# A change to a kernel

A Trainium2 kernel in raw Bass. Each change is traced through the code before it is run; then its result is given, and at the end why.

## The inputs

From the reference program:

~~~python
kernel_name = 'mk_prb_d1_jaxref_r4_59cea6'
~~~

The reference program's inputs, by name, type and shape:

~~~text
L0_attn_x: float32 [2, 2048, 512]
L0_attn_q1_w: float32 [512, 512]
L0_attn_k1_w: float32 [512, 512]
L0_attn_q2_w: float32 [512, 512]
L0_attn_k2_w: float32 [512, 512]
L0_attn_v_w: float32 [512, 512]
L0_attn_o_w: float32 [512, 512]
L0_attn_lambda_param: float32 [16]
L0_ffn_Wr: float32 [512, 32]
L0_ffn_Wg: float32 [32, 512, 352]
L0_ffn_Wu: float32 [32, 512, 352]
L0_ffn_Wd: float32 [32, 352, 512]
L0_ffn_Wsg: float32 [512, 1408]
L0_ffn_Wsu: float32 [512, 1408]
L0_ffn_Wsd: float32 [1408, 512]
L0_ffn_Wse: float32 [512, 1]
~~~

## The kernel

This version passes the check below. Parts that the changes do not touch are left out, as marked.

~~~python
from contextlib import ExitStack
import concourse.bass as bass
from concourse import mybir
ALU = mybir.AluOpType
ACT = mybir.ActivationFunctionType
F32 = mybir.dt.float32
F32R = mybir.dt.float32r
BF16 = mybir.dt.bfloat16
I32 = mybir.dt.int32
U32 = mybir.dt.uint32
AX_X = mybir.AxisListType.X
P = 128
B, S, D = 2, 2048, 512
H, DH = 16, 32
T = B * S
KT = D // P
BLK = 512
NBLK = T // BLK
BPB = S // BLK
TPB = BLK // P
HEADS = B * H
ITERS = HEADS * BPB
E, TOPK, CAP = 32, 4, 64
F, FS = 352, 1408
FN = -(-F // P)
F0 = [min(f * P, F - P) for f in range(FN)]
FPAD = FN * P - F
FSN = FS // P
ROW = D + 16
C_TOK, C_W, C_E = D, D + 1, D + 1 + TOPK
LN_EPS = 1e-5
FAR = 1.0e6
Q_SCALE = float(DH) ** -0.5
NG = 4 * KT
NGV = NG + TPB
def allocators(nc, ctx, stage):
    def sb(name, shape, dt=F32):
        return ctx.enter_context(nc.sbuf_tensor(f"{stage}_{name}", shape, dt))
    def ps(name, shape, dt=F32):
        return ctx.enter_context(nc.psum_tensor(f"{stage}_{name}", shape, dt))
    def sem(name):
        return ctx.enter_context(nc.semaphore(f"{stage}_{name}"))
    return sb, ps, sem
def stand(eng, passed):
    eng.sem_inc(passed, 1)
def linker(eng, order, per_round):
    done = [0]
    def link(ins, i):
        done[0] = done[0] % per_round + 1
        ins.then_inc(order, 1)
        eng.wait_ge(order, i * per_round + done[0])
    return link
def project(nc, x, w_dram, wr_dram, xe, xnt_d, qd, kd, vd, gate_d):
    with ExitStack() as ctx:
        sb, ps, sem = allocators(nc, ctx, "project")
        passed = sem("passed")
        NW = 5
        w = sb("w", [P, NW, KT, D])
        wr = sb("wr", [P, KT, E + 1])
        xin = sb("xin", [P, TPB, D])
        xn = sb("xn", [P, TPB, ROW])
        xnT = sb("xnT", [P, KT, BLK])
        ident = sb("ident", [P, P])
        before = sb("before", [P, P], BF16)
        ones = sb("ones", [P, P], BF16)
        e_iota = sb("e_iota", [P, E])
# ... lines 67 to 85 left out
        gate = sb("gate", [P, NBLK * TPB])
# ... lines 87 to 96 left out
        hi = sb("hi", [P, 2, BLK], F32R)
        lo = sb("lo", [P, 2, BLK], F32R)
        vout = sb("vout", [P, 2, D])
        p_turn = [ps(f"p_turn{j}", [P, KT, P]) for j in range(2)]
        p_proj = [ps(f"p_proj{j}", [P, BLK]) for j in range(4)]
        p_lg = ps("p_lg", [P, TPB, P])
        p_pos = ps("p_pos", [P, TPB, P])
        weights_in, consts, iotas, blank_ready, blank_out = map(sem, ("weights_in", "consts", "iotas", "blank_ready", "blank_out"))
        x_free, x_in, eps_ready, var_ready, std_ready = map(sem, ("x_free", "x_in", "eps_ready", "var_ready", "std_ready"))
        xn_ready, turned, xnT_ready, xnT_out, logits = map(sem, ("xn_ready", "turned", "xnT_ready", "xnT_out", "logits"))
        top_ready, ex_ready, mask_ready, pos_ready, idx_ready = map(sem, ("top_ready", "ex_ready", "mask_ready", "pos_ready", "idx_ready"))
        sent, proj_done, hi_ready, lo_ready, v_ready = map(sem, ("sent", "proj_done", "hi_ready", "lo_ready", "v_ready"))
# ... lines 109 to 112 left out
        @block.sync
        def _(sp):
            for n in range(NW):
                sp.dma_start(w[:, n, :, :], w_dram[n].rearrange("(k p) n -> p k n", p=P)).then_inc(weights_in, 16)
            sp.dma_start(wr[:, :, :], wr_dram.rearrange("(k p) n -> p k n", p=P)).then_inc(weights_in, 16)
            with sp.Fori(0, B) as b:
                with sp.Fori(0, BPB) as c:
                    blk = b * BPB + c
                    for n in range(NG):
                        m, ft = n // KT, n % KT
                        for part, stage, ready in ((0, hi, hi_ready), (1, lo, lo_ready)):
                            sp.wait_ge(ready, blk * NG + n + 1)
                            src = stage[:, n % 2, :].bitcast(F32)
                            if m % 2 == 0:
# ... lines 127 to 143 left out
        def _(pool):
# ... lines 145 to 169 left out
            with pool.Fori(0, NBLK) as i:
                pool.wait_ge(x_free, i + 1)
                pool.dma_start(xin[:, :, :], x[bass.ds(i * BLK, BLK), :].rearrange("(t p) d -> p t d", p=P)).then_inc(x_in, 16)
                pool.wait_ge(idx_ready, i + 1)
                stand(pool, passed)
                for t in range(TPB):
                    for k in range(TOPK):
                        pool.indirect_dma_start(xe, bass.IndirectOffsetOnAxis(idx[:, t, k:k + 1], 0), xn[:, t, :], None,
                                                bounds_check=E * CAP - 1, oob_is_err=False).then_inc(sent, 16)
            pool.wait_ge(sent, NBLK * TPB * TOPK * 16)
        @block.tensor
        def _(pe):
            pe.wait_ge(consts, 5)
            pe.wait_ge(weights_in, (NW + 1) * 16)
            with pe.Fori(0, NBLK) as i:
                pe.wait_ge(xn_ready, i + 1)
                for t in range(TPB):
                    if t >= 2:
                        pe.wait_ge(xnT_ready, i * TPB + t - 1)
                    for k in range(KT):
                        last = pe.transpose(p_turn[t % 2][:, k, :], xn[:, t, k * P:(k + 1) * P], ident[:, :])
                    last.then_inc(turned, 1)
                pe.wait_ge(xnT_ready, i * TPB + TPB)
                for t in range(TPB):
                    for k in range(KT):
                        last = pe.matmul(p_lg[:, t, 0:E + 1], xnT[:, k, t * P:(t + 1) * P], wr[:, k, :],
                                         start=(k == 0), stop=(k == KT - 1))
                last.then_inc(logits, 1)
                for n in range(NGV):
                    if n >= 4:
                        pe.wait_ge(lo_ready, i * NG + n - 3)
                    for k in range(KT):
                        if n < NG:
                            lhs, rhs = w[:, n // KT, k, (n % KT) * P:(n % KT + 1) * P], xnT[:, k, :]
                        else:
                            lhs, rhs = xnT[:, k, (n - NG) * P:(n - NG + 1) * P], w[:, 4, k, :]
                        last = pe.matmul(p_proj[n % 4][:, :], lhs, rhs, start=(k == 0), stop=(k == KT - 1))
                    last.then_inc(proj_done, 1)
                    if n == 5:
                        pe.wait_ge(mask_ready, i + 1)
                        for t in range(TPB):
                            pe.matmul(p_pos[:, t, 0:E], before[:, :], mask[:, t, :], start=True, stop=False)
                            for t2 in range(t):
                                pe.matmul(p_pos[:, t, 0:E], ones[:, :], mask[:, t2, :], start=False, stop=False)
                            last = pe.matmul(p_pos[:, t, 0:E], ones[:, :], carry_b[:, :], start=False, stop=True)
                        last.then_inc(pos_ready, 1)
        @block.scalar
        def _(act):
            act.sem_inc(out_slot[0], 32)
            act.sem_inc(out_slot[1], 32)
            act.sem_inc(v_slot[0], 16)
            act.sem_inc(v_slot[1], 16)
            act.sem_inc(xnT_out, 16)
            def std_of(i):
                act.wait_ge(var_ready, i + 1)
                act.activation(std[:, :], mv[:, :, 1], ACT.Sqrt, bias=eps[:, 0:1]).then_inc(std_ready, 1)
            def a_block(i, more):
                for t in range(TPB):
                    act.wait_ge(turned, i * TPB + t + 1)
                    if t == 0:
                        act.wait_ge(xnT_out, i * 16 + 16)
                    act.activation(xnT[:, :, t * P:(t + 1) * P], p_turn[t % 2][:, :, :], ACT.Copy).then_inc(xnT_ready, 1)
                act.wait_ge(xnT_ready, i * TPB + TPB)
                act.dma_start(xnt_d[bass.ds(i, 1), :, :, :].rearrange("o p k t -> (o p) k t"), xnT[:, :, :]).then_inc(xnT_out, 16)
                act.wait_ge(top_ready, i + 1)
                for t in range(TPB):
                    act.activation(ex[:, t, :], top[:, t, 0:TOPK], ACT.Exp, bias=ntop[:, t:t + 1],
                                   accum_out=exs[:, t:t + 1]).then_inc(ex_ready, 1)
                act.activation(se_e[:, :], lg[:, :, E], ACT.Exp, scale=-1.0).then_inc(ex_ready, 1)
                for n in range(NGV):
                    act.wait_ge(proj_done, i * NGV + n + 1)
                    if n < NG:
                        act.wait_ge(out_slot[n % 2], (i * (NG // 2) + n // 2) * 32 + 32)
                        act.activation(hi[:, n % 2, :], p_proj[n % 4][:, :], ACT.Copy,
                                       scale=Q_SCALE if (n // KT) % 2 == 0 else 1.0).then_inc(hi_ready, 1)
                    else:
                        v = n - NG
                        act.wait_ge(v_slot[v % 2], (i * (TPB // 2) + v // 2) * 16 + 16)
                        act.activation(vout[:, v % 2, :], p_proj[n % 4][:, :], ACT.Copy).then_inc(v_ready, 1)
                    if more and n == 9:
                        std_of(i + 1)
            act.wait_ge(eps_ready, 2)
            std_of(0)
            with act.Fori(0, NBLK - 1) as i:
                a_block(i, True)
            a_block(NBLK - 1, False)
            act.wait_ge(xnT_out, NBLK * 16 + 16)
        @block.vector
        def _(dve):
            dve.memset(eps[:, :], LN_EPS).then_inc(eps_ready, 1)
# ... lines 260 to 265 left out
            def norm(i):
                dve.wait_ge(x_in, i * 16 + 16)
                for t in range(TPB):
                    nlink(dve.bn_stats(stats[:, t, :], xin[:, t, :]), i)
                stand(dve, passed)
                for t in range(TPB):
                    last = dve.bn_aggr(mv[:, t, :], stats[:, t, :])
                last.then_inc(var_ready, 1)
                dve.wait_ge(std_ready, i + 1)
                nlink(dve.reciprocal(rstd[:, :], std[:, :]), i)
                dve.wait_ge(var_ready, i + 1)
                if not isinstance(i, int) or i:
                    dve.wait_ge(sent, i * (TPB * TOPK * 16))
                for t in range(TPB):
                    last = dve.tensor_scalar(xn[:, t, 0:D], xin[:, t, :], mv[:, t, 0:1], rstd[:, t:t + 1], ALU.subtract, ALU.mult)
                last.then_inc(xn_ready, 1)
                dve.tensor_copy(xn[:, :, C_TOK], tok_f[:, :]).then_inc(x_free, 1)
            def route(i):
                dve.wait_ge(logits, i + 1)
                rlink(dve.tensor_copy(lg[:, :, :], p_lg[:, :, 0:E + 1]), i)
                stand(dve, passed)
                for t in range(TPB):
                    last = dve.max(top[:, t, :], lg[:, t, 0:E])
                rlink(last, i)
                stand(dve, passed)
                for t in range(TPB):
                    last = dve.max_index(topi[:, t, :], top[:, t, :], lg[:, t, 0:E])
                rlink(last, i)
                dve.tensor_scalar(ntop[:, :], top[:, :, 0], -1.0, None, ALU.mult).then_inc(top_ready, 1)
                rlink(dve.tensor_copy(xn[:, :, C_E:C_E + TOPK], topi[:, :, 0:TOPK]), i)
                rlink(dve.tensor_tensor(eq[:, :, :, :],
                                        e_iota[:, :].rearrange("p (a b e) -> p a b e", a=1, b=1).broadcast_to([P, TPB, TOPK, E]),
                                        xn[:, :, C_E:C_E + TOPK].rearrange("p t (k a) -> p t k a", a=1).broadcast_to([P, TPB, TOPK, E]),
                                        ALU.is_equal), i)
                with nc.allow_low_precision(reason="0 or 1"):
                    rlink(dve.tensor_reduce(mask[:, :, :], eq[:, :, :, :].rearrange("p t k e -> p t e k"), AX_X, ALU.add), i)
                dve.tensor_reduce(blk_n[:, :], mask[:, :, :].rearrange("p t e -> p e t"), AX_X, ALU.add).then_inc(mask_ready, 1)
                dve.wait_ge(ex_ready, i * (TPB + 1) + TPB + 1)
                rlink(dve.reciprocal(exr[:, :], exs[:, :]), i)
                rlink(dve.tensor_tensor(xn[:, :, C_W:C_W + TOPK], ex[:, :, :],
                                        exr[:, :].rearrange("p (t a) -> p t a", a=1).broadcast_to([P, TPB, TOPK]), ALU.mult), i)
                rlink(dve.tensor_scalar(se_e[:, :], se_e[:, :], 1.0, None, ALU.add), i)
                dve.reciprocal(gate[:, bass.ds(i * TPB, TPB)], se_e[:, :]).then_inc(gate_ready, 1)
# ... lines 309 to 323 left out
            def split(i, ns):
                for n in ns:
                    dve.wait_ge(hi_ready, i * NG + n + 1)
                    dve.scalar_tensor_tensor(lo[:, n % 2, :], p_proj[n % 4][:, :], Q_SCALE if (n // KT) % 2 == 0 else 1.0,
                                             hi[:, n % 2, :].bitcast(F32), ALU.mult, ALU.subtract).then_inc(lo_ready, 1)
            def v_block(i, more):
                route(i)
                split(i, range(0, 6))
                place(i)
                split(i, range(6, 9))
                if more:
                    norm(i + 1)
                split(i, range(9, NG))
            norm(0)
            with dve.Fori(0, NBLK - 1) as i:
                v_block(i, True)
            v_block(NBLK - 1, False)
            dve.wait_ge(idx_ready, NBLK)
HALF = S // 2
TILES = ITERS * TPB
PAIRS = TILES // 2
HUGE = 3.0e38
TURN, MEET, MET, LEAVE = 3, 5, 6, 7
DVE_READS = [(t, 0) for t in range(0, TPB, 2)]
ACT_READS = [(t, n) for t in range(TPB) for n in range(4) if (t, n) not in DVE_READS]
# ... lines 349 to 353 left out
def attend(nc, qd, kd, vd, lam, od):
    with ExitStack() as ctx:
        sb, ps, sem = allocators(nc, ctx, "attend")
        passed = sem("passed")
# ... lines 358 to 519 left out
        def _(act):
            def read(i, t, n):
                act.wait_ge(turned, (i * 4 + t) * 4 + n + 1)
                act.activation(aT[t // 2][:, 4 * n:4 * n + 4, (t % 2) * P:(t % 2 + 1) * P], p_t[n % 2][:, :, :], ACT.Copy)\
                   .then_inc(read_act, 1)
            def exp(i, t, m):
                act.wait_ge(lifted, (i * 4 + t) * 4 + 2 * m + 2)
                act.activation(p[t][m][:, :], p[t][m][:, :], ACT.Exp, bias=nmax[:, t, m:m + 1], scale=-1.0,
                               accum_out=sums[:, t, m:m + 1]).then_inc(expd, 1)
            def step(i, t):
                here, last, old, met = (tile_of(i, t, b) for b in (0, 1, TURN, MET))
                if last:
                    exp(*last, 1)
                if old:
                    if (old[1], 0) in ACT_READS:
                        read(*old, 0)
                    read(*old, 1)
                if here:
                    exp(i, t, 0)
                if old:
                    read(*old, 2)
                    read(*old, 3)
                if t % 2 == 0 and met:
                    act.wait_ge(av_done, met[0] * 2 + met[1] // 2 + 1)
                    act.activation(o_sb[:, :], p_o[:, :], ACT.Copy).then_inc(o_read, 1)
            act.sem_inc(o_read, 1)
            run(act, step)
# ... lines 547 to 599 left out
        def _(pool):
# ... lines 601 to 613 left out
            def scale(i, h, t):
# ... lines 615 to 624 left out
                pool.wait_ge(coefs, 3 * n + 3)
                pool.tensor_tensor(p[t][0][:, g1], p[t][0][:, g1], p[t][1][:, g1], ALU.add).then_inc(scaled, 1)
                pool.tensor_tensor(p[t][1][:, g23], p[t][1][:, g23], coef[:, 0:1].broadcast_to([P, HALF]), ALU.mult).then_inc(scaled, 1)
            with pool.Fori(0, B) as b:
                with pool.Fori(0, H) as h:
# ... lines 630 to 632 left out
def shared(nc, xnt_d, gate_d, wsg, wsu, wsd, acc):
    with ExitStack() as ctx:
        sb, ps, sem = allocators(nc, ctx, "shared")
        wg = sb("wg", [P, KT, FS])
        wu = sb("wu", [P, KT, FS])
        wd = sb("wd", [P, FSN, D])
        gate = sb("gate3", [P, NBLK * TPB])
        gcol = sb("gcol", [P, TPB])
        xT = sb("xT", [P, KT, BLK])
        th = sb("th", [P, 2, BLK])
        gg = sb("gg", [P, 2, BLK])
        hT = sb("hT", [P, FSN, BLK])
        y = sb("y", [P, 2, D])
        zero = sb("zero", [CAP, D])
        p_g = [ps(f"p_g{j}", [P, BLK]) for j in range(2)]
        p_u = [ps(f"p_u{j}", [P, BLK]) for j in range(2)]
        p_y = [ps(f"p_y{j}", [P, D]) for j in range(2)]
        wg_in, wu_in, wd_in, gate_in, x_in, zeroed, zero_out = map(
            sem, ("wg_in", "wu_in", "wd_in", "gate_in", "xT_in", "zeroed", "zero_out"))
        g_done, u_done, th_ready, gg_ready, h_ready, y_done, gcol_ready, y_ready = map(
            sem, ("g_done", "u_done", "th_ready", "gg_ready", "h_ready", "y_done", "gcol_ready", "y_ready"))
        y_slot = [sem(f"y_slot{j}") for j in range(2)]
        block = ctx.enter_context(nc.Block())
        @block.sync
        def _(sp):
            def load(i):
                sp.dma_start(xT[:, :, :], xnt_d[bass.ds(i, 1), :, :, :].rearrange("o p k t -> (o p) k t")).then_inc(x_in, 16)
            def store(i):
                for t in range(TPB):
                    sp.wait_ge(y_ready, i * TPB + t + 3)
                    sp.dma_start(acc[bass.ds(i * BLK + t * P, P), :], y[:, t % 2, :]).then_inc(y_slot[t % 2], 16)
            sp.dma_start(wg[:, :, :], wsg.rearrange("(k p) n -> p k n", p=P)).then_inc(wg_in, 16)
            sp.dma_start(wu[:, :, :], wsu.rearrange("(k p) n -> p k n", p=P)).then_inc(wu_in, 16)
            load(0)
            sp.dma_start(wd[:, :, :], wsd.rearrange("(k p) n -> p k n", p=P)).then_inc(wd_in, 16)
            sp.dma_start(gate[:, :], gate_d).then_inc(gate_in, 16)
            sp.wait_ge(zeroed, 1)
            sp.dma_start(acc[T:T + CAP, :], zero[:, :]).then_inc(zero_out, 16)
            with sp.Fori(1, NBLK) as i:
                sp.wait_ge(u_done, i * FSN)
                load(i)
                store(i - 1)
            store(NBLK - 1)
            sp.wait_ge(zero_out, 16)
            for j in range(2):
                sp.wait_ge(y_slot[j], NBLK * TPB // 2 * 16 + 16)
        @block.gpsimd
        def _(pool):
            pool.memset(zero[:, :], 0.0).then_inc(zeroed, 1)
        @block.tensor
        def _(pe):
            pe.wait_ge(wg_in, 16)
            pe.wait_ge(wu_in, 16)
            pe.wait_ge(wd_in, 16)
            with pe.Fori(0, NBLK) as i:
                pe.wait_ge(x_in, i * 16 + 16)
                for f in range(FSN):
                    if f >= 2:
                        pe.wait_ge(h_ready, i * FSN + f - 1)
                    for w, p, done in ((wg, p_g, g_done), (wu, p_u, u_done)):
                        for k in range(KT):
                            last = pe.matmul(p[f % 2][:, :], w[:, k, f * P:(f + 1) * P], xT[:, k, :], start=(k == 0), stop=(k == KT - 1))
                        last.then_inc(done, 1)
                pe.wait_ge(h_ready, i * FSN + FSN)
                for t in range(TPB):
                    pe.wait_ge(y_ready, i * TPB + t + 1)
                    for f in range(FSN):
                        last = pe.matmul(p_y[t % 2][:, :], hT[:, f, t * P:(t + 1) * P], wd[:, f, :], start=(f == 0), stop=(f == FSN - 1))
                    last.then_inc(y_done, 1)
        @block.scalar
        def _(act):
            act.sem_inc(y_ready, 2)
            act.sem_inc(y_slot[0], 16)
            act.sem_inc(y_slot[1], 16)
            with act.Fori(0, NBLK) as i:
                for f in range(FSN):
                    act.wait_ge(g_done, i * FSN + f + 1)
                    act.activation(th[:, f % 2, :], p_g[f % 2][:, :], ACT.Tanh, scale=0.5).then_inc(th_ready, 1)
                act.wait_ge(gcol_ready, i + 1)
                for t in range(TPB):
                    act.wait_ge(y_done, i * TPB + t + 1)
                    act.wait_ge(y_slot[t % 2], (i * 2 + t // 2) * 16 + 16)
                    act.activation(y[:, t % 2, :], p_y[t % 2][:, :], ACT.Copy, scale=gcol[:, t:t + 1]).then_inc(y_ready, 1)
        @block.vector
        def _(dve):
            dve.wait_ge(gate_in, 16)
            with dve.Fori(0, NBLK) as i:
                for f in range(FSN):
                    dve.wait_ge(th_ready, i * FSN + f + 1)
                    dve.scalar_tensor_tensor(gg[:, f % 2, :], th[:, f % 2, :], 1.0, p_g[f % 2][:, :], ALU.add, ALU.mult)\
                       .then_inc(gg_ready, 1)
                    dve.wait_ge(gg_ready, i * FSN + f + 1)
                    dve.wait_ge(u_done, i * FSN + f + 1)
                    dve.scalar_tensor_tensor(hT[:, f, :], gg[:, f % 2, :], 0.5, p_u[f % 2][:, :], ALU.mult, ALU.mult)\
                       .then_inc(h_ready, 1)
                dve.wait_ge(y_ready, i * TPB + 2)
                dve.tensor_copy(gcol[:, :], gate[:, bass.ds(i * TPB, TPB)]).then_inc(gcol_ready, 1)
def experts(nc, xe, wge, wue, wde, acc):
    with ExitStack() as ctx:
        sb, ps, sem = allocators(nc, ctx, "experts")
        passed = sem("passed")
        wg = [sb(f"ewg{j}", [P, KT, F]) for j in range(2)]
        wu = [sb(f"ewu{j}", [P, KT, F]) for j in range(2)]
        wd = [sb(f"ewd{j}", [P, FN, D]) for j in range(2)]
        rows = [sb(f"rows{j}", [CAP, ROW]) for j in range(2)]
        xT = sb("exT", [P, KT, CAP])
        th = sb("eth", [P, FN, CAP])
        gg = sb("egg", [P, FN, CAP])
        hT = [sb(f"ehT{j}", [P, FN, CAP]) for j in range(2)]
# ... lines 742 to 748 left out
        p_g = ps("ep_g", [P, FN, CAP])
        p_u = ps("ep_u", [P, FN, CAP])
        p_y = [ps(f"ep_y{j}", [CAP, D]) for j in range(2)]
        rows_in = [sem(f"rows_in{j}") for j in range(2)]
        gu_in = [sem(f"gu_in{j}") for j in range(2)]
        wd_in = [sem(f"wd_in{j}") for j in range(2)]
        consts4, iota4, xturned, xT_ready, g_done, u_done, th_ready, gg_ready, h_ready = map(
            sem, ("consts4", "iota4", "xturned", "exT_ready", "eg_done", "eu_done", "eth_ready", "egg_ready", "eh_ready"))
        y_done, ye_ready, w_ready, added, tok_ready = map(sem, ("ey_done", "ye_ready", "w_ready", "added", "tok_ready"))
# ... lines 758 to 760 left out
            def load(e, j, first=True):
                if not first:
                    sp.wait_ge(xturned, e - 1)
                    stand(sp, passed)
                    sp.wait_ge(tok_ready, e)
                    stand(sp, passed)
                sp.dma_start(rows[j][:, :], xe[bass.ds(e * CAP, CAP), :]).then_inc(rows_in[j], 16)
                if not first:
                    sp.wait_ge(u_done, e - 1)
                    stand(sp, passed)
                for w, dram in ((wg, wge), (wu, wue)):
                    sp.dma_start(w[j][:, :, :], dram[bass.ds(e, 1), :, :].rearrange("o (k p) f -> p (o k) f", p=P)).then_inc(gu_in[j], 16)
# ... lines 773 to 792 left out
        def _(pool):
            pool.memset(ident[:, :], 0.0).then_inc(iota4, 1)
            for j in range(2):
                pool.memset(wd[j][0:FPAD, 2, :], 0.0).then_inc(consts4, 1)
            pool.wait_ge(iota4, 1)
            pool.affine_select(out=ident[:, :], in_=ident[:, :], compare_op=ALU.not_equal, fill=1.0, base=0,
                               pattern=[[-1, P]], channel_multiplier=1).then_inc(consts4, 1)
            def add(r):
                for j in range(2):
                    e = r * 2 + j
                    pool.wait_ge(ye_ready, e + 3)
                    if not isinstance(e, int) or e:
                        pool.wait_ge(added, e * 16)
                    stand(pool, passed)
                    pool.indirect_dma_start(acc, bass.IndirectOffsetOnAxis(tok[j][:, :], 0), ye[j][:, :], None,
                                            bounds_check=T + CAP - 1, oob_is_err=True, compute_op=ALU.add).then_inc(added, 16)
            add(0)
            with pool.Fori(1, E // 2) as r:
                add(r)
            pool.wait_ge(added, E * 16)
# ... lines 813 to 858 left out
            def copy_x(e):
                act.wait_ge(xturned, e + 1)
                act.activation(xT[:, :, :], p_x[:, :, 0:CAP], ACT.Copy).then_inc(xT_ready, 1)
# ... lines 862 to 889 left out
        def _(dve):
            dve.memset(now[:, :], 0.0).then_inc(tok_ready, 1)
            def pair(r):
                for j in range(2):
                    e = r * 2 + j
                    dve.wait_ge(th_ready, e + 1)
                    dve.scalar_tensor_tensor(gg[:, :, :], th[:, :, :], 1.0, p_g[:, :, :], ALU.add, ALU.mult).then_inc(gg_ready, 1)
                    dve.wait_ge(gg_ready, e + 1)
                    dve.wait_ge(u_done, e + 1)
                    dve.scalar_tensor_tensor(hT[j][:, :, :], gg[:, :, :], 0.5, p_u[:, :, :], ALU.mult, ALU.mult).then_inc(h_ready, 1)
                    dve.wait_ge(rows_in[j], r * 16 + 16)
                    dve.wait_ge(tok_ready, e + 1)
                    dve.wait_ge(ye_ready, e + 1)
                    if not isinstance(r, int):
                        dve.wait_ge(added, e * 16 - 16)
                    dve.scalar_tensor_tensor(mine[:, :], rows[j][:, C_E:C_E + TOPK], now[:, 0:1], rows[j][:, C_W:C_W + TOPK],
                                             ALU.is_equal, ALU.mult, accum_out=weight[j][:, 0:1]).then_inc(w_ready, 1)
                    dve.wait_ge(w_ready, e * 2 + 1)
                    dve.tensor_copy(tok[j][:, :], rows[j][:, C_TOK:C_TOK + 1]).then_inc(w_ready, 1)
                    dve.wait_ge(w_ready, e * 2 + 2)
                    dve.tensor_scalar(now[:, :], now[:, :], 1.0, None, ALU.add).then_inc(tok_ready, 1)
            pair(0)
            with dve.Fori(1, E // 2) as r:
                pair(r)
def finish(nc, x, od, wo_dram, acc, out):
    with ExitStack() as ctx:
        sb, ps, sem = allocators(nc, ctx, "finish")
# ... lines 917 to 923 left out
        p_y = [ps(f"op_y{j}", [P, D]) for j in range(2)]
        wo_in, consts5, iota5, turned, aT_ready, y_done, xf, done = map(
            sem, ("wo_in", "consts5", "iota5", "oturned", "oaT_ready", "oy_done", "xf", "odone"))
# ... lines 927 to 929 left out
        LOADS = (TPB + 2) * 16
        @block.sync
        def _(sp):
            sp.dma_start(wo[:, :, :], wo_dram.rearrange("(k p) n -> p k n", p=P)).then_inc(wo_in, 16)
            for j in range(2):
                sp.sem_inc(stored[j], 16)
            with sp.Fori(0, B) as b:
                with sp.Fori(0, BPB // 2) as r:
                    for j in range(2):
                        c = r * 2 + j
                        i = b * BPB + c
                        sp.wait_ge(stored[j], (b * (BPB // 2) + r) * 16 + 16)
                        for t in range(TPB):
                            src = od[bass.ds(b, 1), :, bass.ds(c, 1), :, t, :].rearrange("b h c p d -> p (b c h) d")
                            sp.dma_start(a[j][:, t, :].rearrange("p (h d) -> p h d", h=H), src).then_inc(blk_in[j], 16)
                        sp.dma_start(xs[j][:, :, :], x[bass.ds(i * BLK, BLK), :].rearrange("(t p) d -> p t d", p=P)).then_inc(blk_in[j], 16)
                        sp.dma_start(ff[j][:, :, :], acc[bass.ds(i * BLK, BLK), :].rearrange("(t p) d -> p t d", p=P)).then_inc(blk_in[j], 16)
        @block.gpsimd
        def _(pool):
            pool.memset(ident[:, :], 0.0).then_inc(iota5, 1)
            pool.wait_ge(iota5, 1)
            pool.affine_select(out=ident[:, :], in_=ident[:, :], compare_op=ALU.not_equal, fill=1.0, base=0,
                               pattern=[[-1, P]], channel_multiplier=1).then_inc(consts5, 1)
        @block.tensor
        def _(pe):
            def turn(n, j, t):
                for k in range(KT):
                    last = pe.transpose(p_t[t % 2][:, k, :], a[j][:, t, k * P:(k + 1) * P], ident[:, :])
                last.then_inc(turned, 1)
            pe.wait_ge(consts5, 1)
            pe.wait_ge(wo_in, 16)
            with pe.Fori(0, NBLK // 2) as r:
                for j in range(2):
                    pe.wait_ge(blk_in[j], r * LOADS + LOADS)
                    for t in range(TPB):
                        n = (r * 2 + j) * TPB + t
                        turn(n, j, t)
                        pe.wait_ge(aT_ready, n + 1)
                        pe.wait_ge(done, n + 1)
                        for k in range(KT):
                            last = pe.matmul(p_y[t % 2][:, :], aT[t % 2][:, k, :], wo[:, k, :], start=(k == 0), stop=(k == KT - 1))
                        last.then_inc(y_done, 1)
        @block.scalar
        def _(act):
            with act.Fori(0, NBLK // 2) as r:
                for j in range(2):
                    for t in range(TPB):
                        act.wait_ge(turned, (r * 2 + j) * TPB + t + 1)
                        act.activation(aT[t % 2][:, :, :], p_t[t % 2][:, :, :], ACT.Copy).then_inc(aT_ready, 1)
                    act.wait_ge(done, (r * 2 + j) * TPB + TPB + 2)
                    act.dma_start(out[bass.ds((r * 2 + j) * BLK, BLK), :].rearrange("(t p) d -> p t d", p=P), xs[j][:, :, :]).then_inc(stored[j], 16)
            for j in range(2):
                act.wait_ge(stored[j], NBLK // 2 * 16 + 16)
        @block.vector
        def _(dve):
            dve.sem_inc(done, 2)
            with dve.Fori(0, NBLK // 2) as r:
                for j in range(2):
                    dve.wait_ge(blk_in[j], r * LOADS + LOADS)
                    for t in range(TPB):
                        n = (r * 2 + j) * TPB + t
                        dve.tensor_tensor(xs[j][:, t, :], xs[j][:, t, :], ff[j][:, t, :], ALU.add).then_inc(xf, 1)
                        dve.wait_ge(xf, n + 1)
                        dve.wait_ge(y_done, n + 1)
                        dve.tensor_tensor(xs[j][:, t, :], p_y[t % 2][:, :], xs[j][:, t, :], ALU.add).then_inc(done, 1)
def build(nc, x, wq1, wk1, wq2, wk2, wv, wo, lam, wr, wge, wue, wde, wsg, wsu, wsd, out):
    def dram(name, shape):
        return nc.dram_tensor(name, shape, F32, kind="Internal").ap()
    xe = dram("xe", [E * CAP, ROW])
    xnt_d = dram("xnt_d", [NBLK, P, KT, BLK])
    qd = dram("qd", [B, H, BPB, 2 * DH, 2, BLK])
    kd = dram("kd", [B, H, 2 * DH, 2, S])
    vd = dram("vd", [B, H, P, S // P, DH])
    gate_d = dram("gate_d", [P, NBLK * TPB])
    od = dram("od", [B, H, BPB, P, TPB, DH])
    acc = dram("acc", [T + CAP, D])
# ... lines 1006 to 1011 left out
def kernel(**inputs):
# ... lines 1013 to 1026 left out
    args = [nc.dram_tensor(f"in_{n}", v.shape, F32, kind="ExternalInput").ap() for n, v in arrays.items()]
    out = nc.dram_tensor("out", [T, D], F32, kind="ExternalOutput").ap()
# ... lines 1029 to 1032 left out
~~~

## The check

Each version is built for the chip and then run in the instruction-level simulator with its race detector on. The run must end, and the outputs must be finite and agree with the reference within bounds. A version can fail by a data race, a semaphore race, a deadlock, NaN or inf, wrong values, a read of memory that it has not written, or a refusal by the build. The simulator fills memory that was never written with NaN and refuses most reads of bytes that still belong to an earlier tile.

## Change 1, to the kernel above

~~~diff
--- before.py
+++ after.py
@@ -31,6 +31,9 @@
 LN_EPS = 1e-5
 FAR = 1.0e6
 Q_SCALE = float(DH) ** -0.5
+SBLK = 256
+NSB = T // SBLK
+TPS = SBLK // P
 NG = 4 * KT
 NGV = NG + TPB
 def allocators(nc, ctx, stage):
@@ -41,6 +44,10 @@
     def sem(name):
         return ctx.enter_context(nc.semaphore(f"{stage}_{name}"))
     return sb, ps, sem
+def products(pe, out, a, b, first, last):
+    pe.matmul(out, a[0], b[0], start=first, stop=False)
+    pe.matmul(out, a[1], b[0], start=False, stop=False)
+    return pe.matmul(out, a[0], b[1], start=False, stop=last)
 def stand(eng, passed):
     eng.sem_inc(passed, 1)
 def linker(eng, order, per_round):
@@ -55,11 +62,13 @@
         sb, ps, sem = allocators(nc, ctx, "project")
         passed = sem("passed")
         NW = 5
-        w = sb("w", [P, NW, KT, D])
+        w = [sb(f"w_{part}", [P, NW, KT, D], F32R) for part in ("hi", "lo")]
+        w_raw = [sb(f"w_raw{j}", [P, KT, D]) for j in range(2)]
         wr = sb("wr", [P, KT, E + 1])
         xin = sb("xin", [P, TPB, D])
         xn = sb("xn", [P, TPB, ROW])
         xnT = sb("xnT", [P, KT, BLK])
+        xT2 = [sb(f"xT_{part}", [P, KT, BLK], F32R) for part in ("hi", "lo")]
         ident = sb("ident", [P, P])
         before = sb("before", [P, P], BF16)
         ones = sb("ones", [P, P], BF16)
@@ -101,6 +110,8 @@
         p_proj = [ps(f"p_proj{j}", [P, BLK]) for j in range(4)]
         p_lg = ps("p_lg", [P, TPB, P])
         p_pos = ps("p_pos", [P, TPB, P])
+        w_in = [sem(f"w_in{n}") for n in range(NW)]
+        w_hi, w_split, x_hi, x_split = map(sem, ("w_hi", "w_split", "x_hi", "x_split"))
         weights_in, consts, iotas, blank_ready, blank_out = map(sem, ("weights_in", "consts", "iotas", "blank_ready", "blank_out"))
         x_free, x_in, eps_ready, var_ready, std_ready = map(sem, ("x_free", "x_in", "eps_ready", "var_ready", "std_ready"))
         xn_ready, turned, xnT_ready, xnT_out, logits = map(sem, ("xn_ready", "turned", "xnT_ready", "xnT_out", "logits"))
@@ -113,7 +124,9 @@
         @block.sync
         def _(sp):
             for n in range(NW):
-                sp.dma_start(w[:, n, :, :], w_dram[n].rearrange("(k p) n -> p k n", p=P)).then_inc(weights_in, 16)
+                if n >= 2:
+                    sp.wait_ge(w_split, (n - 1) * KT)
+                sp.dma_start(w_raw[n % 2][:, :, :], w_dram[n].rearrange("(k p) n -> p k n", p=P)).then_inc(w_in[n], 16)
             sp.dma_start(wr[:, :, :], wr_dram.rearrange("(k p) n -> p k n", p=P)).then_inc(weights_in, 16)
             with sp.Fori(0, B) as b:
                 with sp.Fori(0, BPB) as c:
@@ -180,7 +193,8 @@
         @block.tensor
         def _(pe):
             pe.wait_ge(consts, 5)
-            pe.wait_ge(weights_in, (NW + 1) * 16)
+            pe.wait_ge(weights_in, 16)
+            pe.wait_ge(w_split, NW * KT)
             with pe.Fori(0, NBLK) as i:
                 pe.wait_ge(xn_ready, i + 1)
                 for t in range(TPB):
@@ -195,15 +209,18 @@
                         last = pe.matmul(p_lg[:, t, 0:E + 1], xnT[:, k, t * P:(t + 1) * P], wr[:, k, :],
                                          start=(k == 0), stop=(k == KT - 1))
                 last.then_inc(logits, 1)
+                pe.wait_ge(x_split, i * TPB + TPB)
                 for n in range(NGV):
                     if n >= 4:
                         pe.wait_ge(lo_ready, i * NG + n - 3)
                     for k in range(KT):
                         if n < NG:
-                            lhs, rhs = w[:, n // KT, k, (n % KT) * P:(n % KT + 1) * P], xnT[:, k, :]
+                            lhs = [part[:, n // KT, k, (n % KT) * P:(n % KT + 1) * P] for part in w]
+                            rhs = [part[:, k, :] for part in xT2]
                         else:
-                            lhs, rhs = xnT[:, k, (n - NG) * P:(n - NG + 1) * P], w[:, 4, k, :]
-                        last = pe.matmul(p_proj[n % 4][:, :], lhs, rhs, start=(k == 0), stop=(k == KT - 1))
+                            lhs = [part[:, k, (n - NG) * P:(n - NG + 1) * P] for part in xT2]
+                            rhs = [part[:, 4, k, :] for part in w]
+                        last = products(pe, p_proj[n % 4][:, :], lhs, rhs, k == 0, k == KT - 1)
                     last.then_inc(proj_done, 1)
                     if n == 5:
                         pe.wait_ge(mask_ready, i + 1)
@@ -219,7 +236,11 @@
             act.sem_inc(out_slot[1], 32)
             act.sem_inc(v_slot[0], 16)
             act.sem_inc(v_slot[1], 16)
-            act.sem_inc(xnT_out, 16)
+            act.sem_inc(xnT_out, 64)
+            for n in range(NW):
+                act.wait_ge(w_in[n], 16)
+                for k in range(KT):
+                    act.activation(w[0][:, n, k, :], w_raw[n % 2][:, k, :], ACT.Copy).then_inc(w_hi, 1)
             def std_of(i):
                 act.wait_ge(var_ready, i + 1)
                 act.activation(std[:, :], mv[:, :, 1], ACT.Sqrt, bias=eps[:, 0:1]).then_inc(std_ready, 1)
@@ -227,10 +248,15 @@
                 for t in range(TPB):
                     act.wait_ge(turned, i * TPB + t + 1)
                     if t == 0:
-                        act.wait_ge(xnT_out, i * 16 + 16)
+                        act.wait_ge(xnT_out, i * 64 + 64)
+                    act.activation(xT2[0][:, :, t * P:(t + 1) * P], p_turn[t % 2][:, :, :], ACT.Copy).then_inc(x_hi, 1)
                     act.activation(xnT[:, :, t * P:(t + 1) * P], p_turn[t % 2][:, :, :], ACT.Copy).then_inc(xnT_ready, 1)
-                act.wait_ge(xnT_ready, i * TPB + TPB)
-                act.dma_start(xnt_d[bass.ds(i, 1), :, :, :].rearrange("o p k t -> (o p) k t"), xnT[:, :, :]).then_inc(xnT_out, 16)
+                act.wait_ge(x_split, i * TPB + TPB)
+                stand(act, passed)
+                for part in range(2):
+                    for half in range(BLK // SBLK):
+                        act.dma_start(xnt_d[bass.ds(i * (BLK // SBLK) + half, 1), :, part, :, :].rearrange("o p k t -> (o p) k t"),
+                                      xT2[part][:, :, half * SBLK:(half + 1) * SBLK].bitcast(F32)).then_inc(xnT_out, 16)
                 act.wait_ge(top_ready, i + 1)
                 for t in range(TPB):
                     act.activation(ex[:, t, :], top[:, t, 0:TOPK], ACT.Exp, bias=ntop[:, t:t + 1],
@@ -253,7 +279,7 @@
             with act.Fori(0, NBLK - 1) as i:
                 a_block(i, True)
             a_block(NBLK - 1, False)
-            act.wait_ge(xnT_out, NBLK * 16 + 16)
+            act.wait_ge(xnT_out, NBLK * 64 + 64)
         @block.vector
         def _(dve):
             dve.memset(eps[:, :], LN_EPS).then_inc(eps_ready, 1)
@@ -280,6 +306,12 @@
                     last = dve.tensor_scalar(xn[:, t, 0:D], xin[:, t, :], mv[:, t, 0:1], rstd[:, t:t + 1], ALU.subtract, ALU.mult)
                 last.then_inc(xn_ready, 1)
                 dve.tensor_copy(xn[:, :, C_TOK], tok_f[:, :]).then_inc(x_free, 1)
+            def split_x(i):
+                for t in range(TPB):
+                    dve.wait_ge(xnT_ready, i * TPB + t + 1)
+                    dve.wait_ge(x_hi, i * TPB + t + 1)
+                    xt = slice(t * P, (t + 1) * P)
+                    dve.tensor_tensor(xT2[1][:, :, xt], xnT[:, :, xt], xT2[0][:, :, xt].bitcast(F32), ALU.subtract).then_inc(x_split, 1)
             def route(i):
                 dve.wait_ge(logits, i + 1)
                 rlink(dve.tensor_copy(lg[:, :, :], p_lg[:, :, 0:E + 1]), i)
@@ -327,6 +359,7 @@
                     dve.scalar_tensor_tensor(lo[:, n % 2, :], p_proj[n % 4][:, :], Q_SCALE if (n // KT) % 2 == 0 else 1.0,
                                              hi[:, n % 2, :].bitcast(F32), ALU.mult, ALU.subtract).then_inc(lo_ready, 1)
             def v_block(i, more):
+                split_x(i)
                 route(i)
                 split(i, range(0, 6))
                 place(i)
@@ -335,6 +368,11 @@
                     norm(i + 1)
                 split(i, range(9, NG))
             norm(0)
+            for n in range(NW):
+                for k in range(KT):
+                    dve.wait_ge(w_hi, n * KT + k + 1)
+                    dve.tensor_tensor(w[1][:, n, k, :], w_raw[n % 2][:, k, :], w[0][:, n, k, :].bitcast(F32), ALU.subtract)\
+                       .then_inc(w_split, 1)
             with dve.Fori(0, NBLK - 1) as i:
                 v_block(i, True)
             v_block(NBLK - 1, False)
@@ -633,100 +671,167 @@
 def shared(nc, xnt_d, gate_d, wsg, wsu, wsd, acc):
     with ExitStack() as ctx:
         sb, ps, sem = allocators(nc, ctx, "shared")
-        wg = sb("wg", [P, KT, FS])
-        wu = sb("wu", [P, KT, FS])
-        wd = sb("wd", [P, FSN, D])
+        wg, wu = ([sb(f"{name}_{part}", [P, KT, FS], F32R) for part in ("hi", "lo")] for name in ("wg", "wu"))
+        wd = [sb(f"wd_{part}", [P, FSN, D], F32R) for part in ("hi", "lo")]
+        raw = [sb(f"raw{j}", [P, 2, KT, P]) for j in range(2)]
+        raw_d = [sb(f"raw_d{j}", [P, D]) for j in range(2)]
         gate = sb("gate3", [P, NBLK * TPB])
-        gcol = sb("gcol", [P, TPB])
-        xT = sb("xT", [P, KT, BLK])
-        th = sb("th", [P, 2, BLK])
-        gg = sb("gg", [P, 2, BLK])
-        hT = sb("hT", [P, FSN, BLK])
+        gcol = sb("gcol", [P, TPS])
+        xT = sb("sxT", [P, 2, KT, SBLK], F32R)
+        th = sb("th", [P, 2, SBLK])
+        gg = sb("gg", [P, 2, SBLK])
+        h = sb("h", [P, 2, SBLK])
+        hT = [sb(f"hT_{part}", [P, FSN, SBLK], F32R) for part in ("hi", "lo")]
         y = sb("y", [P, 2, D])
         zero = sb("zero", [CAP, D])
         p_g = [ps(f"p_g{j}", [P, BLK]) for j in range(2)]
         p_u = [ps(f"p_u{j}", [P, BLK]) for j in range(2)]
         p_y = [ps(f"p_y{j}", [P, D]) for j in range(2)]
-        wg_in, wu_in, wd_in, gate_in, x_in, zeroed, zero_out = map(
-            sem, ("wg_in", "wu_in", "wd_in", "gate_in", "xT_in", "zeroed", "zero_out"))
-        g_done, u_done, th_ready, gg_ready, h_ready, y_done, gcol_ready, y_ready = map(
-            sem, ("g_done", "u_done", "th_ready", "gg_ready", "h_ready", "y_done", "gcol_ready", "y_ready"))
+        gu_in = [sem(f"sgu_in{j}") for j in range(2)]
+        wd_in = [sem(f"swd_in{j}") for j in range(2)]
+        gate_in, x_in, zeroed, zero_out = map(sem, ("gate_in", "xT_in", "zeroed", "zero_out"))
+        w_hi, w_split, d_hi, d_split, hi_ready = map(sem, ("sw_hi", "sw_split", "sd_hi", "sd_split", "sh_hi"))
+        g_done, u_done, th_ready, gg_ready, f_ready, h_ready, y_done, gcol_ready, y_ready = map(
+            sem, ("g_done", "u_done", "th_ready", "gg_ready", "f_ready", "h_ready", "y_done", "gcol_ready", "y_ready"))
         y_slot = [sem(f"y_slot{j}") for j in range(2)]
         block = ctx.enter_context(nc.Block())
+        def gu_piece(f, n):
+            return [part[:, :, f * P:(f + 1) * P] for part in (wg, wu)[n]]
         @block.sync
         def _(sp):
             def load(i):
-                sp.dma_start(xT[:, :, :], xnt_d[bass.ds(i, 1), :, :, :].rearrange("o p k t -> (o p) k t")).then_inc(x_in, 16)
+                sp.dma_start(xT[:, :, :, :].bitcast(F32).rearrange("p s k t -> p (s k t)"),
+                             xnt_d[bass.ds(i, 1), :, :, :, :].rearrange("o p s k t -> (o p) (s k t)")).then_inc(x_in, 16)
+            def load_d(f):
+                if f >= 2:
+                    sp.wait_ge(d_split, f - 1)
+                sp.dma_start(raw_d[f % 2][:, :], wsd[f * P:(f + 1) * P, :]).then_inc(wd_in[f % 2], 16)
             def store(i):
-                for t in range(TPB):
-                    sp.wait_ge(y_ready, i * TPB + t + 3)
-                    sp.dma_start(acc[bass.ds(i * BLK + t * P, P), :], y[:, t % 2, :]).then_inc(y_slot[t % 2], 16)
-            sp.dma_start(wg[:, :, :], wsg.rearrange("(k p) n -> p k n", p=P)).then_inc(wg_in, 16)
-            sp.dma_start(wu[:, :, :], wsu.rearrange("(k p) n -> p k n", p=P)).then_inc(wu_in, 16)
-            load(0)
-            sp.dma_start(wd[:, :, :], wsd.rearrange("(k p) n -> p k n", p=P)).then_inc(wd_in, 16)
-            sp.dma_start(gate[:, :], gate_d).then_inc(gate_in, 16)
+                for t in range(TPS):
+                    sp.wait_ge(y_ready, i * TPS + t + 3)
+                    sp.dma_start(acc[bass.ds(i * SBLK + t * P, P), :], y[:, t, :]).then_inc(y_slot[t], 16)
+            for f in range(FSN):
+                if f >= 2:
+                    sp.wait_ge(w_split, 2 * f - 2)
+                for n, dram in enumerate((wsg, wsu)):
+                    sp.dma_start(raw[f % 2][:, n, :, :], dram[:, f * P:(f + 1) * P].rearrange("(k p) n -> p k n", p=P)).then_inc(gu_in[f % 2], 16)
+                if f == 0:
+                    load(0)
+                    sp.dma_start(gate[:, :], gate_d).then_inc(gate_in, 16)
+                if f >= 2:
+                    load_d(f - 2)
+            load_d(FSN - 2)
+            load_d(FSN - 1)
             sp.wait_ge(zeroed, 1)
             sp.dma_start(acc[T:T + CAP, :], zero[:, :]).then_inc(zero_out, 16)
-            with sp.Fori(1, NBLK) as i:
+            with sp.Fori(1, NSB) as i:
                 sp.wait_ge(u_done, i * FSN)
                 load(i)
                 store(i - 1)
-            store(NBLK - 1)
+            store(NSB - 1)
             sp.wait_ge(zero_out, 16)
             for j in range(2):
-                sp.wait_ge(y_slot[j], NBLK * TPB // 2 * 16 + 16)
+                sp.wait_ge(y_slot[j], NSB * 16 + 16)
         @block.gpsimd
         def _(pool):
             pool.memset(zero[:, :], 0.0).then_inc(zeroed, 1)
         @block.tensor
         def _(pe):
-            pe.wait_ge(wg_in, 16)
-            pe.wait_ge(wu_in, 16)
-            pe.wait_ge(wd_in, 16)
-            with pe.Fori(0, NBLK) as i:
+            def one(i, first=False):
                 pe.wait_ge(x_in, i * 16 + 16)
                 for f in range(FSN):
                     if f >= 2:
-                        pe.wait_ge(h_ready, i * FSN + f - 1)
-                    for w, p, done in ((wg, p_g, g_done), (wu, p_u, u_done)):
+                        pe.wait_ge(f_ready, i * FSN + f - 1)
+                    for n, (w, p, done) in enumerate(((wg, p_g, g_done), (wu, p_u, u_done))):
+                        if first:
+                            pe.wait_ge(w_split, 2 * f + n + 1)
                         for k in range(KT):
-                            last = pe.matmul(p[f % 2][:, :], w[:, k, f * P:(f + 1) * P], xT[:, k, :], start=(k == 0), stop=(k == KT - 1))
+                            last = products(pe, p[f % 2][:, 0:SBLK], [part[:, k, f * P:(f + 1) * P] for part in w],
+                                            [xT[:, part, k, :] for part in range(2)], k == 0, k == KT - 1)
                         last.then_inc(done, 1)
-                pe.wait_ge(h_ready, i * FSN + FSN)
-                for t in range(TPB):
-                    pe.wait_ge(y_ready, i * TPB + t + 1)
+                for t in range(TPS):
+                    pe.wait_ge(y_ready, i * TPS + t + 1)
                     for f in range(FSN):
-                        last = pe.matmul(p_y[t % 2][:, :], hT[:, f, t * P:(t + 1) * P], wd[:, f, :], start=(f == 0), stop=(f == FSN - 1))
+                        if t == 0:
+                            pe.wait_ge(h_ready, i * FSN + f + 1)
+                            if first:
+                                pe.wait_ge(d_split, f + 1)
+                        last = products(pe, p_y[t][:, :], [part[:, f, t * P:(t + 1) * P] for part in hT],
+                                        [part[:, f, :] for part in wd], f == 0, f == FSN - 1)
                     last.then_inc(y_done, 1)
+            one(0, first=True)
+            with pe.Fori(1, NSB) as i:
+                one(i)
         @block.scalar
         def _(act):
             act.sem_inc(y_ready, 2)
             act.sem_inc(y_slot[0], 16)
             act.sem_inc(y_slot[1], 16)
-            with act.Fori(0, NBLK) as i:
-                for f in range(FSN):
-                    act.wait_ge(g_done, i * FSN + f + 1)
-                    act.activation(th[:, f % 2, :], p_g[f % 2][:, :], ACT.Tanh, scale=0.5).then_inc(th_ready, 1)
+            def halve_gu(f):
+                act.wait_ge(gu_in[f % 2], f // 2 * 32 + 32)
+                for n in range(2):
+                    act.activation(gu_piece(f, n)[0], raw[f % 2][:, n, :, :], ACT.Copy).then_inc(w_hi, 1)
+            def halve_d(f):
+                act.wait_ge(wd_in[f % 2], f // 2 * 16 + 16)
+                act.activation(wd[0][:, f, :], raw_d[f % 2][:, :], ACT.Copy).then_inc(d_hi, 1)
+            def one(i, first=False):
+                for f in range(FSN + 1):
+                    if f < FSN:
+                        if first and f < FSN - 2:
+                            halve_gu(f + 2)
+                        act.wait_ge(g_done, i * FSN + f + 1)
+                        act.activation(th[:, f % 2, :], p_g[f % 2][:, 0:SBLK], ACT.Tanh, scale=0.5).then_inc(th_ready, 1)
+                    if first and f:
+                        halve_d(f - 1)
+                    if f:
+                        act.wait_ge(f_ready, i * FSN + f)
+                        act.activation(hT[0][:, f - 1, :], h[:, (f - 1) % 2, :], ACT.Copy).then_inc(hi_ready, 1)
                 act.wait_ge(gcol_ready, i + 1)
-                for t in range(TPB):
-                    act.wait_ge(y_done, i * TPB + t + 1)
-                    act.wait_ge(y_slot[t % 2], (i * 2 + t // 2) * 16 + 16)
-                    act.activation(y[:, t % 2, :], p_y[t % 2][:, :], ACT.Copy, scale=gcol[:, t:t + 1]).then_inc(y_ready, 1)
+                for t in range(TPS):
+                    act.wait_ge(y_done, i * TPS + t + 1)
+                    act.wait_ge(y_slot[t], i * 16 + 16)
+                    act.activation(y[:, t, :], p_y[t][:, :], ACT.Copy, scale=gcol[:, t:t + 1]).then_inc(y_ready, 1)
+            for f in range(2):
+                halve_gu(f)
+            one(0, first=True)
+            with act.Fori(1, NSB) as i:
+                one(i)
         @block.vector
         def _(dve):
+            def rest_gu(f):
+                for n in range(2):
+                    w_h, w_l = gu_piece(f, n)
+                    dve.wait_ge(w_hi, 2 * f + n + 1)
+                    dve.tensor_tensor(w_l, raw[f % 2][:, n, :, :], w_h.bitcast(F32), ALU.subtract).then_inc(w_split, 1)
+            def rest_d(f):
+                dve.wait_ge(d_hi, f + 1)
+                dve.tensor_tensor(wd[1][:, f, :], raw_d[f % 2][:, :], wd[0][:, f, :].bitcast(F32), ALU.subtract).then_inc(d_split, 1)
+            def one(i, first=False):
+                for f in range(FSN + 1):
+                    if f < FSN:
+                        if first and f < FSN - 2:
+                            rest_gu(f + 2)
+                        dve.wait_ge(th_ready, i * FSN + f + 1)
+                        dve.scalar_tensor_tensor(gg[:, f % 2, :], th[:, f % 2, :], 1.0, p_g[f % 2][:, 0:SBLK], ALU.add, ALU.mult)\
+                           .then_inc(gg_ready, 1)
+                        dve.wait_ge(gg_ready, i * FSN + f + 1)
+                        dve.wait_ge(u_done, i * FSN + f + 1)
+                        dve.scalar_tensor_tensor(h[:, f % 2, :], gg[:, f % 2, :], 0.5, p_u[f % 2][:, 0:SBLK], ALU.mult, ALU.mult)\
+                           .then_inc(f_ready, 1)
+                    if first and f:
+                        rest_d(f - 1)
+                    if f:
+                        dve.wait_ge(hi_ready, i * FSN + f)
+                        dve.tensor_tensor(hT[1][:, f - 1, :], h[:, (f - 1) % 2, :], hT[0][:, f - 1, :].bitcast(F32), ALU.subtract)\
+                           .then_inc(h_ready, 1)
+                dve.wait_ge(y_ready, i * TPS + 2)
+                dve.tensor_copy(gcol[:, :], gate[:, bass.ds(i * TPS, TPS)]).then_inc(gcol_ready, 1)
+            for f in range(2):
+                rest_gu(f)
             dve.wait_ge(gate_in, 16)
-            with dve.Fori(0, NBLK) as i:
-                for f in range(FSN):
-                    dve.wait_ge(th_ready, i * FSN + f + 1)
-                    dve.scalar_tensor_tensor(gg[:, f % 2, :], th[:, f % 2, :], 1.0, p_g[f % 2][:, :], ALU.add, ALU.mult)\
-                       .then_inc(gg_ready, 1)
-                    dve.wait_ge(gg_ready, i * FSN + f + 1)
-                    dve.wait_ge(u_done, i * FSN + f + 1)
-                    dve.scalar_tensor_tensor(hT[:, f, :], gg[:, f % 2, :], 0.5, p_u[f % 2][:, :], ALU.mult, ALU.mult)\
-                       .then_inc(h_ready, 1)
-                dve.wait_ge(y_ready, i * TPB + 2)
-                dve.tensor_copy(gcol[:, :], gate[:, bass.ds(i * TPB, TPB)]).then_inc(gcol_ready, 1)
+            one(0, first=True)
+            with dve.Fori(1, NSB) as i:
+                one(i)
 def experts(nc, xe, wge, wue, wde, acc):
     with ExitStack() as ctx:
         sb, ps, sem = allocators(nc, ctx, "experts")
@@ -996,7 +1101,7 @@
     def dram(name, shape):
         return nc.dram_tensor(name, shape, F32, kind="Internal").ap()
     xe = dram("xe", [E * CAP, ROW])
-    xnt_d = dram("xnt_d", [NBLK, P, KT, BLK])
+    xnt_d = dram("xnt_d", [NSB, P, 2, KT, SBLK])
     qd = dram("qd", [B, H, BPB, 2 * DH, 2, BLK])
     kd = dram("kd", [B, H, 2 * DH, 2, S])
     vd = dram("vd", [B, H, P, S // P, DH])
~~~

### Trace

1. The diff, hunk by hunk.
 - Constants: SBLK=256, NSB=16, TPS=2.
 - `products`: three matmuls per product, hi·hi, lo·hi, hi·lo.
 - project buffers: `w` becomes two F32R tensors; new `w_raw` (2 slots) and `xT2` hi/lo.
 - project semaphores: `w_in[0..4]`, `w_hi`, `w_split`, `x_hi`, `x_split`.
 - project SP: weights stream through `w_raw[n % 2]`, gated by `w_split`.
 - project PE: waits for `weights_in` 16, `w_split` 20 and `x_split`; uses `products` into `p_proj`.
 - project ACT: a weight-rounding loop after the opening increments; `x_hi` writes; four output DMAs counted by 64 in `xnT_out`.
 - project DVE: `split_x`, its call in `v_block`, and a weight-remainder loop after `norm(0)`.
 - shared: rewritten on 256-token blocks with hi/lo operands and streamed weights.
 - build: `xnt_d` is [16, P, 2, 4, 256].

2. Space. In project the large items are `w` 2 × 40,960, `w_raw` 2 × 8,192, `xT2` 2 × 8,192, `xnT` and `xin` 8,192 each, `xn` 8,448, and `hi`, `lo`, `vout` 4,096 each: about 150 KiB before small unseen tensors. In shared: `wg` and `wu` 90,112, `wd` 45,056, raw 12,288, `sxT` 8,192, `th`, `gg`, `h` 6,144, `hT` 22,528, `y` 4,096, `zero` 2,048, plus 136 bytes, which is 190,600. The Trainium skill's SBUF page gives about 208 KiB usable, 212,992 bytes, so shared has more than 20 KiB spare. PSUM is unchanged in both stages.

3. `products` and accumulation. Per group, k=0 has start on its first matmul only, and the last matmul of k=3 has stop. `p_proj` is [P, 512] fp32, one bank each, and shared writes columns 0:256 of separate banks. The zero region is one bank, so no other open group shares it. Operands are F32R on both sides, and the moving width is 512 or 256. Nothing is wrong here.

4. SP weight stream in project. `if n >= 2: sp.wait_ge(w_split, (n - 1) * KT)`. n=0 and n=1 load `w_raw[0]` and `w_raw[1]` at once. n=2 waits for `w_split` 4, n=3 for 8, n=4 for 12. Is slot 0 free at 4? The four DVE subtractions of n=0 have then finished, and each waited for the ACT copy of its piece through `w_hi`, so both readers are done. Reuse of the slot is ordered. The question left is whether `w_split` can reach 4.

5. Who raises `w_split`? Only the DVE loop `dve.tensor_tensor(w[1][:, n, k, :], w_raw[n % 2][:, k, :], ...).then_inc(w_split, 1)`. It stands after `norm(0)` in the DVE program. VectorE's stream runs in order, so this loop does not begin before `norm(0)` gets past all its waits.

6. What does `norm(0)` need? It waits for `x_in` 16, issues `bn_stats` and `bn_aggr`, raises `var_ready` to 1, then executes `dve.wait_ge(std_ready, i + 1)`, here 1. The printed increment of `std_ready` is in `std_of`, on ACT: `act.activation(std[:, :], ...).then_inc(std_ready, 1)`.

7. Where is `std_of(0)` in ACT's program? The opening increments come first, then the new loop `for n in range(NW): act.wait_ge(w_in[n], 16)` with four copies each, then only definitions, then `act.wait_ge(eps_ready, 2)` and `std_of(0)`. The definitions emit nothing, so the whole weight loop precedes `std_of(0)`.

8. Run it.
 - SP loads n=0 and n=1, then stops at `w_split >= 4` with `w_split` 0.
 - ACT passes `w_in[0]`, makes four copies (`w_hi` 4), passes `w_in[1]`, makes four more (`w_hi` 8), then stops at `w_in[2] >= 16` with `w_in[2]` 0.
 - DVE reaches `std_ready >= 1` with `std_ready` 0.
 SP needs DVE's loop, DVE needs ACT's `std_of(0)`, and ACT needs SP's third load. Could a slower or faster DMA break the ring? No: each engine stands at its own wait, and the only increments that satisfy them lie behind the other two.

9. Could unseen lines break it? Lines 260 to 265 sit in DVE before `norm` and lines 309 to 323 hold later helpers; neither can move `norm(0)` behind the loop or put ACT's `std_of(0)` ahead of its own loop, both of which are printed. `std_ready` and `w_split` would need a stray increment from a left-out line; `w_split` is a name the diff itself introduces, and the diff shows every line it adds, so none exists for it. The unchanged kernel closed its ring through ACT reaching `std_of(0)` without waiting for weights, so a hidden early increment of `std_ready` would have been an unordered release of `std` there.

10. Can a fault come earlier? Before the ring closes, ACT writes `w[0]` from `w_raw` after its own per-n DMA semaphore, one DMA per `w_in[n]`, so no partial count is shared. DVE touches `xin`, `stats`, `mv`, none of them changed. ACT's F32R output from SBUF is the same kind of write as into `hi`. The DMA views with `.bitcast(F32)` keep the element size, and `(s k t)` is contiguous on both sides, so shape and bytes agree: 2·4·256 per partition.

11. The remaining places, briefly.
 - `xT2` reuse: ACT waits for `xnT_out` i·64+64, which covers all four DMAs of the previous block, and the new `turned` comes after PE's earlier products. Ordered.
 - `xnT`: `x_split` is awaited by ACT before its DMAs, so DVE's read is finished before the next overwrite.
 - `p_turn`: `x_hi` precedes `xnT_ready` on ACT, so the bank is released after both reads.
 - shared: `halve_gu(f + 2)` needs `gu_in` of f+2, whose load waits for `w_split` 2f+2, raised by `rest_gu(f)`, already issued two trips earlier. SP at f=4 issues the gu load before `load_d(2)` waits for `d_split` 1, which `rest_d(0)` gives in trip 1. That start-up closes, unlike the one in project.

12. Forecast: a deadlock in project at start-up, certain on every schedule. SP waits for `w_split` 4, DVE for `std_ready` 1 and ACT for `w_in[2]` 16. No other fault was found that would be met first.

Verdict before the run: it deadlocks (chance of passing: 3 in 100).

### Result

The version deadlocked.

~~~text
DeadlockException: Deadlock detected!
simulate(): machine quiescent with 18 timeline(s) still parked — deadlock:
  core 0 I-1218: parked on SemWait { wait: SyncWait { sync_type: semaphore, id: 119, ant_name: Some("project_std_ready"), wait_mode: sem_ge_imm, wait_value: Some(1), wait_reg: None }, receive_overhead_ns: 7 }
  core 0 I-429: parked on SemWait { wait: SyncWait { sync_type: semaphore, id: 129, ant_name: Some("project_idx_ready"), wait_mode: sem_ge_reg, wait_value: None, wait_reg: Some("Pool_tmp_418") }, receive_overhead_ns: 8 }
  core 0 I-485: parked on SemWait { wait: SyncWait { sync_type: semaphore, id: 110, ant_name: Some("project_weights_in"), wait_mode: sem_ge_imm, wait_value: Some(16), wait_reg: None }, receive_overhead_ns: 12 }
  core 0 I-55: parked on SemWait { wait: SyncWait { sync_type: semaphore, id: 107, ant_name: Some("project_w_split"), wait_mode: sem_ge_imm, wait_value: Some(4), wait_reg: None }, receive_overhead_ns: 0 }
  core 0 I-863: parked on SemWait { wait: SyncWait { sync_type: semaphore, id: 103, ant_name: Some("project_w_in2"), wait_mode: sem_ge_imm, wait_value: Some(16), wait_reg: None }, receive_overhead_ns: 8 }
[cut]
~~~

## Trying a fix

Step 8 of the trace found this ring: `project_std_ready` 1 is DVE's wait, `project_w_split` 4 is SP's, and `project_w_in2` 16 is ACT's. Running the DVE remainder loop before `norm(0)` frees SP and then ACT; `project_idx_ready` and `project_weights_in` 16 only follow.

~~~diff
--- before.py
+++ after.py
@@ -368,5 +368,4 @@
                     norm(i + 1)
                 split(i, range(9, NG))
-            norm(0)
             for n in range(NW):
                 for k in range(KT):
@@ -374,4 +373,5 @@
                     dve.tensor_tensor(w[1][:, n, k, :], w_raw[n % 2][:, k, :], w[0][:, n, k, :].bitcast(F32), ALU.subtract)\
                        .then_inc(w_split, 1)
+            norm(0)
             with dve.Fori(0, NBLK - 1) as i:
                 v_block(i, True)
~~~

The DVE loop now needs only `w_hi`, ACT's loop only `w_in[n]`, and SP's only `w_split`, so all 20 pieces finish before `norm(0)` meets `std_of(0)`. No count, buffer or slot release changes. The shared start-up also closes when recounted. The remaining risk is a race or a numeric fault that the deadlock hid in the rewritten stages, most of which have never run. Chance of passing: 80 in 100.

The patched version passed the check.

The pass confirms that DVE's remainder loop, placed before `norm(0)`, opens the ring, and that no hidden fault stops the check; the patched version was not run on a chip. It cures the fault and keeps the whole change. DVE now begins `norm(0)` only after it has issued all 20 subtractions of the weight stream. Moving ACT's copy loop behind `std_of(0)` is another place to mend by the printed order.

## Why change 1 failed

The deciding rule comes from the code: engines that run their programs in order deadlock when each one's missing increment lies behind another's parked wait. The Trainium skill's page on debugging hangs lists unsatisfiable semaphore waits as a cause of kernel hangs, so a chip would hang too; not run.

Before the change SP's weight loads waited for nothing and PE alone waited for them, so ACT reached `std_of(0)` without needing a weight.

The trace in hindsight. The forecast was right, and by the real cause, which steps 5 to 8 place.

Step 3 is false in part, without effect on the verdict. "shared writes columns 0:256" fits `p_g` and `p_u`, but `p_y[t][:, :]` takes 512 columns, and its group accumulates over f from 0 to 10, not over k.

Step 9 rested partly on left-out lines when it excluded a hidden increment of `std_ready`. The message settles that: DVE is still parked there at 1. DVE also got past the `x_in` wait that step 6 lists.

Step 11 held that the start-up of `shared` closes. The patched version ran through it and passed.

To carry over. When a one-shot load becomes a stream through two slots, write down for each engine what stands before the loop that frees a slot, and check that no engine waits, ahead of its own part of the stream, for an increment that another engine gives only behind a part of the stream that cannot finish without the first. An answer behind the streaming loop is safe when the asker waits for it behind its own loop too: in the patched version `std_of(0)` still stands behind ACT's copies.
